# Graph attention kernel: scratch buffers of the prologue regrouped, with the query and key bias columns loaded from their own DRAM tensor

A Trainium2 kernel in raw Bass, reviewed for correctness before it was run.

## The reference

~~~python
import numpy as np
import jax
import jax.numpy as jnp
def _softmax(x, axis=-1):
    return jax.nn.softmax(x, axis=axis)
def _gelu(x):
    return jax.nn.gelu(x, approximate=True)
def _silu(x):
    return jax.nn.silu(x)
def _sigmoid(x):
    return jax.nn.sigmoid(x)
def _layernorm(x, axis=-1, eps=1e-05):
    m = jnp.mean(x, axis=axis, keepdims=True)
    v = jnp.var(x, axis=axis, keepdims=True)
    return (x - m) / jnp.sqrt(v + eps)
def _scatter_add(tgt, idx, src, axis=0):
    return tgt.at[idx].add(src)
def _segment_sum(src, seg, n):
    return jax.ops.segment_sum(src, seg, n)
kernel_name = 'mk_adj_preln_d1_adj_r2_1bc152'
def setup_inputs(seed: int=0):
    np.random.seed(seed)
    _w = jnp.asarray
    def _rec_inputs():
        import jax
        import jax.numpy as jnp
        _gk = jax.random.key(seed)
        x = -0.0002928 + 1 * jax.random.normal(jax.random.fold_in(_gk, 1), (4096, 256), jnp.float32)
        _w = (1.0 + jnp.arange(4096, dtype=jnp.float32)) ** (-0.5)
        _w = _w / _w.mean()
        _pij = jnp.clip(0.00195312 * _w[:, None] * _w[None, :], 0.0, 1.0)
        _a = jax.random.uniform(jax.random.fold_in(_gk, 2), (4096, 4096)) < _pij
        _a = jnp.logical_or(_a, jnp.swapaxes(_a, -1, -2))
        _a = jnp.logical_or(_a, jnp.eye(4096, dtype=bool))
        _af = _a.astype(jnp.float32)
        _af = _af * jax.random.uniform(jax.random.fold_in(_gk, 3), (4096, 4096), jnp.float32, 0.05, 5.41998)
        adj = _af
        return (x, adj)
    x, adj = _rec_inputs()
    def _L0_gnn_setup():
        import jax, jax.numpy as jnp
        import numpy as np
        N = 4096
        D = 256
        key = jax.random.key(seed)
        ks = jax.random.split(key, 6)
        s = 1.0 / np.sqrt(D)
        return {'x': jax.random.normal(ks[0], (N, D), jnp.float32), 'spatial_encoding': jax.random.normal(ks[1], (N, N), jnp.float32), 'edge_encoding': jax.random.normal(ks[2], (N, N), jnp.float32), 'Wq': jax.random.normal(ks[3], (D, D), jnp.float32) * s, 'bq': jnp.zeros((D,), jnp.float32), 'Wk': jax.random.normal(ks[4], (D, D), jnp.float32) * s, 'bk': jnp.zeros((D,), jnp.float32), 'Wv': jax.random.normal(ks[5], (D, D), jnp.float32) * s, 'bv': jnp.zeros((D,), jnp.float32)}
    _L0_gnn_all = _L0_gnn_setup()
    _L0_gnn_in = {k: v for k, v in _L0_gnn_all.items() if k in ('Wq', 'bq', 'Wk', 'bk', 'Wv', 'bv')}
    del _L0_gnn_all
    return {'x': x, 'adj': adj, 'L0_gnn_Wq': _L0_gnn_in['Wq'], 'L0_gnn_bq': _L0_gnn_in['bq'], 'L0_gnn_Wk': _L0_gnn_in['Wk'], 'L0_gnn_bk': _L0_gnn_in['bk'], 'L0_gnn_Wv': _L0_gnn_in['Wv'], 'L0_gnn_bv': _L0_gnn_in['bv']}
def reference(x, adj, L0_gnn_Wq, L0_gnn_bq, L0_gnn_Wk, L0_gnn_bk, L0_gnn_Wv, L0_gnn_bv):
    import jax
    import jax.numpy as jnp
    def _L0_gnn_ref(x, spatial_encoding, edge_encoding, Wq, bq, Wk, bk, Wv, bv):
        import jax, jax.numpy as jnp
        import numpy as np
        N = 4096
        D = 256
        q = x @ Wq.T + bq
        k = x @ Wk.T + bk
        v = x @ Wv.T + bv
        scale = 1.0 / jnp.sqrt(jnp.asarray(q.shape[-1], q.dtype))
        a = q @ k.T * scale + spatial_encoding + edge_encoding
        attn = jax.nn.softmax(a, axis=-1)
        return attn @ v
    h = jnp.maximum(_layernorm(x, axis=-1), 0.0)
    x = x + _L0_gnn_ref(h, adj, adj, L0_gnn_Wq, L0_gnn_bq, L0_gnn_Wk, L0_gnn_bk, L0_gnn_Wv, L0_gnn_bv)
    return x
_drawn_inputs = setup_inputs
def setup_inputs(seed=0):
    import zlib
    import numpy as np
    out = dict(_drawn_inputs(seed))
    spreads = {'L0_gnn_bq': (0.0, 0.71), 'L0_gnn_bk': (0.0, 0.8), 'L0_gnn_bv': (0.0, 0.1)}
    factors = {}
    for name, (base, spread) in spreads.items():
        noise = np.random.default_rng([zlib.crc32(name.encode()), seed]).standard_normal(out[name].shape)
        drawn = base * np.exp(spread * noise) if base else spread * noise
        out[name] = jnp.asarray(drawn.astype(out[name].dtype))
    for name, factor in factors.items():
        out[name] = (out[name] * factor).astype(out[name].dtype)
    return out
~~~

## The kernel before

This version failed with a data race:

~~~text
RaceCondition: Single-core race (core 0)
WRITE(ones) without proper synchronization with prior op WRITE(x_rows) that updates x_tile_loaded0 to 16, but this WRITE only waited on x_tile_loaded0 >= 0. The prior op is SDMA packets on HWDGE queue of SP (qSPDynamicHW) engines 0,1,2,3,4,5,6,7,8,9,10,11,12,13,14,15 (#0 on engine 0).
Prior Instruction I-52 :  SP DMACopy out=[dt.float32@x_rows_set:[[2048, 128], [1, 256]]] in=[dt.float32@in_x_set:[[1024, 128], [1, 256]]] queue=qSPDynamicHW mode=Copy oob_is_err=True cce_op=AluOpType.bypass single_packet=False ant_dge_precooked=True  update:S[x_tile_loaded0]+=16
Current Instruction I-637 :  PL Memset out=[dt.float32@ones_set:[[128, 128], [1, 128]]] mode=Const constant=1065353216 
~~~

~~~python
import concourse.bass as bass
from concourse import mybir
from contextlib import ExitStack
def graph_attention_kernel(nc, x_groups, adj_units, w_pack, bv, out):
    f32 = mybir.dt.float32
    f32r = mybir.dt.float32r
    ALU = mybir.AluOpType
    ACT = mybir.ActivationFunctionType
    AX = mybir.AxisListType
    P = 128
    D = 256
    DB = D // P
    GROUPS, _, GT, _ = x_groups.shape
    TILES = GROUPS * GT
    BLOCKS, UNITS = adj_units.shape[0], adj_units.shape[1]
    QB = adj_units.shape[4]
    QS = QB // P
    KT = adj_units.shape[3]
    BANK = KT * QB
    STEPS = BLOCKS * UNITS
    LAG = UNITS + 4
    RING = 23
    PB = 3
    FIRST = UNITS
    EPS = 1e-5
    QSCALE = 0.5 * float(D) ** -0.5
    WB = 2 * DB * D + DB * D
    VW = D + 2
    ctx = ExitStack()
    with ctx:
        def sb(name, shape, dt=f32, within=ctx):
            return within.enter_context(nc.sbuf_tensor(name, shape, dt))
        def sem(name):
            return ctx.enter_context(nc.semaphore(name))
        hT = sb("hT", [P, 2, DB, TILES * P], f32r)
        v = sb("v", [P, TILES, D + VW], f32r)
        qhl = sb("qhl", [P, 2, 2, DB, QB], f32r)
        G = sb("G", [P, 2, DB, D], f32r)
        ident = sb("ident", [P, P])
        bv_rows = sb("bv_rows", [P, D])
        acc = sb("acc", [P, BANK])
        row_max = sb("row_max", [P, QS])
        row_shift = sb("row_shift", [P, QS])
        max_rows = sb("max_rows", [P, QS, P])
        m_row = sb("m_row", [P, 2, QB])
        row_terms = sb("row_terms", [P, TILES])
        query_bias = sb("query_bias", [P, DB])
        term_bias = sb("term_bias", [P, 1])
        inv_sum = sb("inv_sum", [P, QS])
        ring_a = sb("ring_a", [P, FIRST, BANK])
        with ExitStack() as early:
            wqk = sb("wqk", [P, 2, 2, DB, D], f32r, early)
            w_all = sb("w_all", [P, WB * 1 + DB + 2 * DB], f32, early)
            ones = sb("ones", [P, P], f32, early)
            bias_products = sb("bias_products", [P, DB], f32, early)
        ring_b = sb("ring_b", [P, RING - FIRST, BANK])
        with ExitStack() as prelude:
            x_rows = sb("x_rows", [P, 2, GT, D], f32, prelude)
            wv_T = sb("wv_T", [P, 2, DB, VW], f32r, prelude)
            stats = sb("stats", [P, GT, 6], f32, prelude)
            mean_var = sb("mean_var", [P, 2, GT, 2], f32, prelude)
            var_eps = sb("var_eps", [P, GT], f32, prelude)
            minus_half = sb("minus_half", [P, GT], f32, prelude)
            rstd = sb("rstd", [P, 2, GT], f32, prelude)
        p_hi = sb("p_hi", [P, PB, KT, QB], f32r)
        p_lo = sb("p_lo", [P, PB, KT, QB], f32r)
        x_res = sb("x_res", [P, QS, D])
        ps = ctx.enter_context(nc.psum_tensor("ps", [P, 8, BANK], f32))
        S_BANK, E_BANK, O_BANK, A_BANK, X_BANK = 0, 2, 4, 6, 7
        HT_BANK, V_BANKS = 2, (4, 6)
        wqk_nat = w_all[:, 0:2 * DB * D].rearrange("p (w o i) -> p w o i", w=2, o=DB)
        wv_nat = w_all[:, 2 * DB * D:WB].rearrange("p (i o) -> p i o", i=DB)
        bq_col = w_all[:, WB:WB + DB]
        bk_pair = w_all[:, WB + DB:WB + 3 * DB].rearrange("p (k n) -> p k n", k=DB)
        def slot(s):
            n = s % RING
            return ring_a[:, n, :] if n < FIRST else ring_b[:, n - FIRST, :]
        def slot_tiles(s):
            return slot(s).rearrange("p (k q) -> p k q", k=KT)
        def bank_tiles(n):
            return ps[:, n, :].rearrange("p (k q) -> p k q", k=KT)
        s_wqk = sem("wq_wk_loaded")
        s_wv = sem("wv_biases_loaded")
        s_bv = sem("bv_loaded")
        s_x0 = [sem(f"x_tile_loaded{j}") for j in range(GT)]
        s_x = [sem(f"x_rows_loaded{b}") for b in range(2)]
        s_adj = [sem(f"adj_loaded{n}") for n in range(RING)]
        s_xr = sem("x_res_loaded")
        s_out = sem("out_stored")
        s_zero = sem("ident_zeroed")
        s_ident = sem("ident_made")
        s_const = sem("constants_made")
        s_nhi = sem("wq_wk_hi_written")
        s_nlo = sem("wq_wk_lo_written")
        s_whi = sem("wv_hi_written")
        s_wlo = sem("wv_lo_written")
        s_bb = sem("bias_products_ready")
        s_g = sem("G_done")
        s_ghi = sem("G_hi_written")
        s_glo = sem("G_lo_written")
        s_bmm = sem("bias_terms_done")
        s_uhi = sem("wq_bk_hi_written")
        s_ulo = sem("wq_bk_lo_written")
        s_stat = sem("bn_stats_done")
        s_mv = sem("mean_var_ready")
        s_ve = sem("var_eps_ready")
        s_rstd = sem("rstd_ready")
        s_norm = sem("x_normalized")
        s_ht = sem("h_transposed")
        s_hhi = sem("h_hi_written")
        s_hlo = sem("h_lo_written")
        s_vmm = sem("v_projected")
        s_vhi = sem("v_hi_written")
        s_vlo = sem("v_lo_written")
        s_qmm = sem("q_projected")
        s_qhi = sem("q_hi_written")
        s_qlo = sem("q_lo_written")
        s_score = sem("scores_done")
        s_add = sem("logits_written")
        s_acc = sem("running_max_written")
        s_turn = sem("max_turned")
        s_red = sem("row_max_reduced")
        s_shift = sem("row_max_shifted")
        s_rows = sem("row_max_spread")
        s_bcast = sem("row_max_broadcast")
        s_m = sem("row_max_in_rows")
        s_sub = sem("max_subtracted")
        s_exp = sem("exp_written")
        s_phi = sem("p_hi_written")
        s_plo = sem("p_lo_written")
        s_pv = sem("pv_done")
        s_inv = sem("inv_sum_ready")
        s_xb = sem("x_res_biased")
        s_fin = sem("result_ready")
        block = ctx.enter_context(nc.Block())
        @block.sync
        def _(sp):
            def load_adj(s):
                if s >= RING:
                    sp.wait_ge(s_exp, s - RING + 1)
                sp.dma_start(slot(s), adj_units[s // UNITS, s % UNITS].rearrange("p k q -> p (k q)"))\
                    .then_inc(s_adj[s % RING], 16)
            def load_x(g):
                if g >= 2:
                    sp.wait_ge(s_ht, DB * (g - 2) + DB)
                sp.dma_start(x_rows[:, g % 2], x_groups[g]).then_inc(s_x[g % 2], 16)
            def load_x_res(b):
                if b > 0:
                    sp.wait_ge(s_out, 16 * b)
                sp.dma_start(x_res[:, :, :], x_groups[b * QS // GT, :, b * QS % GT:b * QS % GT + QS])\
                    .then_inc(s_xr, 16)
            def store(b):
                sp.wait_ge(s_fin, b + 1)
                sp.dma_start(out[b], x_res[:, :, :]).then_inc(s_out, 16)
            for j in range(2):
                sp.dma_start(x_rows[:, 0, j], x_groups[0, :, j]).then_inc(s_x0[j], 16)
            sp.dma_start(w_all[:, 0:2 * DB * D], w_pack[:, 0:2 * DB * D]).then_inc(s_wqk, 16)
            for j in range(2, GT):
                sp.dma_start(x_rows[:, 0, j], x_groups[0, :, j]).then_inc(s_x0[j], 16)
            sp.dma_start(w_all[:, 2 * DB * D:], w_pack[:, 2 * DB * D:]).then_inc(s_wv, 16)
            load_x(1)
            sp.dma_start(bv_rows[:, :], bass.AP(bv.tensor, 0, [[0, P], [1, D]])).then_inc(s_bv, 16)
            for s in range(2):
                load_adj(s)
            for g in range(2, GROUPS):
                load_x(g)
                load_adj(2 * g - 2)
                load_adj(2 * g - 1)
            for s in range(2 * GROUPS - 2, FIRST):
                load_adj(s)
            sp.wait_ge(s_ulo, 1)
            sp.wait_ge(s_glo, 1)
            sp.wait_ge(s_bmm, 1)
            for s in range(FIRST, RING):
                load_adj(s)
            for s in range(RING, STEPS):
                load_adj(s)
                b, u = s // UNITS, s % UNITS
                if b >= 3 and u == 4:
                    store(b - 3)
                if b >= 2 and u == 5:
                    if b == 2:
                        sp.wait_ge(s_vmm, TILES // 2)
                    load_x_res(b - 2)
            for b in range(BLOCKS - 3, BLOCKS):
                store(b)
                if b + 1 < BLOCKS:
                    load_x_res(b + 1)
            sp.wait_ge(s_out, 16 * BLOCKS)
        @block.gpsimd
        def _(pool):
            nc.gpsimd.memset(ident[:, :], 0.0).then_inc(s_zero, 1)
            pool.wait_ge(s_zero, 1)
            nc.gpsimd.affine_select(out=ident[:, :], in_=ident[:, :], compare_op=ALU.not_equal, fill=1.0,
                                    base=0, pattern=[[-1, P]], channel_multiplier=1).then_inc(s_ident, 1)
            nc.gpsimd.memset(minus_half[:, :], -0.5)
            nc.gpsimd.memset(ones[:, :], 1.0)
            nc.gpsimd.memset(v[:, :, D:VW].bitcast(f32), 1.0).then_inc(s_const, 1)
            pool.wait_ge(s_const, 1)
            def make_rstd(g):
                pool.wait_ge(s_mv, g + 1)
                nc.gpsimd.tensor_scalar(var_eps[:, :], mean_var[:, g % 2, :, 1], EPS, 1.0, ALU.add, ALU.mult)\
                    .then_inc(s_ve, 1)
                pool.wait_ge(s_ve, g + 1)
                nc.gpsimd.tensor_tensor(rstd[:, g % 2], var_eps[:, :], minus_half[:, :], ALU.pow).then_inc(s_rstd, 1)
            def normalize(g):
                pool.wait_ge(s_rstd, g + 1)
                for j in range(GT):
                    last = nc.gpsimd.tensor_scalar(x_rows[:, g % 2, j], x_rows[:, g % 2, j],
                                                   mean_var[:, g % 2, j, 0:1], rstd[:, g % 2, j:j + 1],
                                                   ALU.subtract, ALU.mult)
                last.then_inc(s_norm, 1)
            make_rstd(0)
            for g in range(1, GROUPS):
                make_rstd(g)
                normalize(g)
            pool.wait_ge(s_bv, 16)
            for w in range(STEPS):
                b, u = w // UNITS, w % UNITS
                if u == 0:
                    pool.wait_ge(s_m, b + 1)
                m = m_row[:, b % 2].rearrange("p (one q) -> p one q", one=1).broadcast_to([P, KT, QB])
                nc.gpsimd.tensor_tensor(slot_tiles(w), slot_tiles(w), m, ALU.subtract).then_inc(s_sub, 1)
                if u == UNITS - 4:
                    pool.wait_ge(s_xr, 16 * (b + 1))
                    at = bv_rows[:, :].rearrange("p (one d) -> p one d", one=1).broadcast_to([P, QS, D])
                    nc.gpsimd.tensor_tensor(x_res[:, :, :], x_res[:, :, :], at, ALU.add).then_inc(s_xb, 1)
        @block.tensor
        def _(pe):
            pe.wait_ge(s_ident, 1)
            def transpose_h(g):
                pe.wait_ge(s_norm, g + 1)
                for ib in range(DB):
                    if g > 0:
                        pe.wait_ge(s_hlo, DB * (g - 1) + ib + 1)
                    for j in range(GT):
                        last = nc.tensor.transpose(ps[:, HT_BANK + ib, j * P:(j + 1) * P],
                                                   x_rows[:, g % 2, j, ib * P:(ib + 1) * P], ident[:, :])
                    last.then_inc(s_ht, 1)
            def split_product(dst, lhs, rhs):
                n = 0
                for ib in range(DB):
                    for a, c in ((0, 0), (0, 1), (1, 0)):
                        last = nc.tensor.matmul(dst, lhs(a, ib), rhs(c, ib), start=(n == 0), stop=(n == 3 * DB - 1))
                        n += 1
                return last
            def multiply_weights():
                pe.wait_ge(s_nlo, 2)
                for m in range(DB):
                    last = split_product(ps[:, V_BANKS[1], m * D:(m + 1) * D],
                                         lambda a, ob: wqk[:, 0, a, ob, m * P:(m + 1) * P],
                                         lambda a, ob: wqk[:, 1, a, ob, :])
                last.then_inc(s_g, 1)
                pe.wait_ge(s_bb, 1)
                for m in range(DB):
                    for ob in range(DB):
                        nc.tensor.matmul(ps[:, V_BANKS[0], 2 * m:2 * m + 2], wqk_nat[:, 0, ob, m * P:(m + 1) * P],
                                         bk_pair[:, ob, :], start=(ob == 0), stop=(ob == DB - 1))
                for m in range(DB):
                    for ob in range(DB):
                        nc.tensor.matmul(ps[:, V_BANKS[0], 2 * DB + m:2 * DB + m + 1],
                                         wqk_nat[:, 1, ob, m * P:(m + 1) * P],
                                         bq_col[:, ob:ob + 1], start=(ob == 0), stop=(ob == DB - 1))
                for ob in range(DB):
                    last = nc.tensor.matmul(ps[:, V_BANKS[0], 3 * DB:3 * DB + 1], ones[:, :],
                                            bias_products[:, ob:ob + 1], start=(ob == 0), stop=(ob == DB - 1))
                last.then_inc(s_bmm, 1)
            def project_q(b):
                if b == 1:
                    pe.wait_ge(s_qlo, 1)
                if b >= 2:
                    pe.wait_ge(s_red, b - 1)
                for ob in range(DB):
                    last = split_product(ps[:, X_BANK, ob * QB:(ob + 1) * QB],
                                         lambda a, ib: G[:, a, ib, ob * P:(ob + 1) * P],
                                         lambda a, ib: hT[:, a, ib, b * QB:(b + 1) * QB])
                last.then_inc(s_qmm, 1)
            def project_v(g, pair):
                if g > 0:
                    pe.wait_ge(s_vlo, 2 * (g - 1) + pair + 1)
                for n in range(2):
                    t = GT * g + 2 * pair + n
                    last = split_product(ps[:, V_BANKS[pair] + n, 0:VW],
                                         lambda a, ib: hT[:, a, ib, t * P:(t + 1) * P],
                                         lambda c, ib: wv_T[:, c, ib, :])
                last.then_inc(s_vmm, 1)
            def scores(s):
                b, u = s // UNITS, s % UNITS
                if u == 0:
                    pe.wait_ge(s_qlo, b + 1)
                if s >= 2:
                    pe.wait_ge(s_add, s - 1)
                for k in range(KT):
                    at = (KT * u + k) * P
                    last = split_product(ps[:, S_BANK + s % 2, k * QB:(k + 1) * QB],
                                         lambda a, ib: hT[:, a, ib, at:at + P],
                                         lambda c, ib: qhl[:, b % 2, c, ib, :])
                last.then_inc(s_score, 1)
            def turn_max(b):
                pe.wait_ge(s_acc, b + 1)
                if b + 1 < BLOCKS:
                    pe.wait_ge(s_qlo, b + 2)
                for i in range(QS):
                    for k in range(KT):
                        last = nc.tensor.transpose(ps[:, X_BANK, (i * KT + k) * P:(i * KT + k + 1) * P],
                                                   acc[:, k * QB + i * P:k * QB + (i + 1) * P], ident[:, :])
                last.then_inc(s_turn, 1)
            def spread_max(b):
                pe.wait_ge(s_rows, b + 1)
                for i in range(QS):
                    last = nc.tensor.transpose(ps[:, X_BANK, i * P:(i + 1) * P], max_rows[:, i, :], ident[:, :])
                last.then_inc(s_bcast, 1)
            def weigh_values(w):
                b, u = w // UNITS, w % UNITS
                if u == 0 and b > 0:
                    pe.wait_ge(s_fin, b)
                pe.wait_ge(s_plo, w + 1)
                for k in range(KT):
                    n = KT * u + k
                    for i in range(QS):
                        hi = p_hi[:, w % PB, k, i * P:(i + 1) * P]
                        lo = p_lo[:, w % PB, k, i * P:(i + 1) * P]
                        nc.tensor.matmul(ps[:, O_BANK + i, 0:VW], hi, v[:, n, 0:VW], start=(n == 0), stop=False)
                        nc.tensor.matmul(ps[:, O_BANK + i, 0:D], hi, v[:, n, VW:VW + D], start=False, stop=False)
                        last = nc.tensor.matmul(ps[:, O_BANK + i, 0:VW], lo, v[:, n, 0:VW], start=False,
                                                stop=(n == TILES - 1))
                last.then_inc(s_pv, 1)
            multiply_weights()
            transpose_h(0)
            pe.wait_ge(s_glo, 1)
            pe.wait_ge(s_hlo, DB)
            project_q(0)
            project_q(1)
            pe.wait_ge(s_ulo, 1)
            for g in range(GROUPS):
                if g + 1 < GROUPS:
                    transpose_h(g + 1)
                if g > 0:
                    pe.wait_ge(s_hlo, DB * g + DB)
                project_v(g, 0)
                scores(2 * g)
                if g == 0:
                    pe.wait_ge(s_qlo, 2)
                project_v(g, 1)
                scores(2 * g + 1)
            pe.wait_ge(s_vlo, 2 * GROUPS)
            for s in range(FIRST, STEPS + LAG):
                b, u = s // UNITS, s % UNITS
                if s < STEPS:
                    scores(s)
                if u == 0 and b <= BLOCKS:
                    turn_max(b - 1)
                if u == 1 and b <= BLOCKS:
                    spread_max(b - 1)
                if u == UNITS // 2 and b + 1 < BLOCKS:
                    project_q(b + 1)
                if s >= LAG:
                    weigh_values(s - LAG)
        @block.scalar
        def _(act):
            act.wait_ge(s_wqk, 16)
            for w in range(2):
                nc.scalar.copy(wqk[:, w, 0], wqk_nat[:, w]).then_inc(s_nhi, 1)
            def h_hi(g):
                for ib in range(DB):
                    act.wait_ge(s_ht, DB * g + ib + 1)
                    nc.scalar.activation(hT[:, 0, ib, g * GT * P:(g + 1) * GT * P], ps[:, HT_BANK + ib, :],
                                         ACT.Relu).then_inc(s_hhi, 1)
            def q_hi(b):
                act.wait_ge(s_qmm, b + 1)
                if b >= 2:
                    act.wait_ge(s_score, UNITS * (b - 1))
                for ob in range(DB):
                    nc.scalar.activation(qhl[:, b % 2, 0, ob, :], ps[:, X_BANK, ob * QB:(ob + 1) * QB], ACT.Identity,
                                         bias=query_bias[:, ob:ob + 1]).then_inc(s_qhi, 1)
            def v_hi(g, pair):
                act.wait_ge(s_vmm, 2 * g + pair + 1)
                t = GT * g + 2 * pair
                at = ps[:, V_BANKS[pair]:V_BANKS[pair] + 2, :]
                nc.scalar.copy(v[:, t:t + 2, 0:D], at[:, :, 0:D])
                nc.scalar.activation(row_terms[:, t:t + 2], at[:, :, D], ACT.Identity, bias=term_bias[:, :],
                                     scale=QSCALE).then_inc(s_vhi, 1)
            act.wait_ge(s_wv, 16)
            nc.scalar.copy(wv_T[:, 0, :, 0:D], wv_nat).then_inc(s_whi, 1)
            act.wait_ge(s_g, 1)
            nc.scalar.mul(G[:, 0], ps[:, V_BANKS[1], :].rearrange("p (i o) -> p i o", i=DB), QSCALE).then_inc(s_ghi, 1)
            act.wait_ge(s_bmm, 1)
            nc.scalar.copy(wv_T[:, 0, :, D:VW], ps[:, V_BANKS[0], 0:2 * DB].rearrange("p (i n) -> p i n", n=2))
            nc.scalar.mul(query_bias[:, :], ps[:, V_BANKS[0], 2 * DB:3 * DB], QSCALE)
            nc.scalar.mul(term_bias[:, :], ps[:, V_BANKS[0], 3 * DB:3 * DB + 1], QSCALE).then_inc(s_uhi, 1)
            h_hi(0)
            act.wait_ge(s_uhi, 1)
            q_hi(0)
            q_hi(1)
            for g in range(GROUPS):
                if g + 1 < GROUPS:
                    h_hi(g + 1)
                v_hi(g, 0)
                v_hi(g, 1)
            def exponential(w):
                act.wait_ge(s_sub, w + 1)
                if w >= 2:
                    act.wait_ge(s_plo, w - 1)
                nc.scalar.activation(ps[:, E_BANK + w % 2, :], slot(w), ACT.Exp, scale=2.0).then_inc(s_exp, 1)
            def write_p_hi(w):
                act.wait_ge(s_exp, w + 1)
                if w >= PB:
                    act.wait_ge(s_pv, w - PB + 1)
                nc.scalar.copy(p_hi[:, w % PB], bank_tiles(E_BANK + w % 2)).then_inc(s_phi, 1)
            def keep_max(b):
                act.wait_ge(s_bcast, b + 1)
                nc.scalar.copy(m_row[:, b % 2], ps[:, X_BANK, 0:QB]).then_inc(s_m, 1)
            for s in range(FIRST, STEPS + LAG):
                b, u = s // UNITS, s % UNITS
                if LAG - 1 <= s < STEPS + LAG - 1:
                    write_p_hi(s - LAG + 1)
                if u == 1 and b <= BLOCKS:
                    keep_max(b - 1)
                if LAG - 2 <= s < STEPS + LAG - 2:
                    exponential(s - LAG + 2)
                if u == UNITS // 2 and b + 1 < BLOCKS:
                    q_hi(b + 1)
        @block.vector
        def _(dve):
            def group_stats(g):
                for j in range(GT):
                    if g == 0:
                        dve.wait_ge(s_x0[j], 16)
                    elif j == 0:
                        dve.wait_ge(s_x[g % 2], 16 * ((g + 1) // 2) if g % 2 else 16 * (g // 2))
                    nc.vector.bn_stats(stats[:, j], x_rows[:, g % 2, j]).then_inc(s_stat, 1)
                dve.wait_ge(s_stat, GT * g + GT)
                for j in range(GT):
                    last = nc.vector.bn_aggr(mean_var[:, g % 2, j], stats[:, j])
                last.then_inc(s_mv, 1)
            def h_lo(g):
                for ib in range(DB):
                    dve.wait_ge(s_hhi, DB * g + ib + 1)
                    hi, lo = (hT[:, a, ib, g * GT * P:(g + 1) * GT * P] for a in range(2))
                    nc.vector.scalar_tensor_tensor(lo, ps[:, HT_BANK + ib, :], 0.0, hi.bitcast(f32), ALU.max,
                                                   ALU.subtract).then_inc(s_hlo, 1)
            def q_lo(b):
                for ob in range(DB):
                    dve.wait_ge(s_qhi, DB * b + ob + 1)
                    last = nc.vector.scalar_tensor_tensor(qhl[:, b % 2, 1, ob, :],
                                                          ps[:, X_BANK, ob * QB:(ob + 1) * QB],
                                                          query_bias[:, ob:ob + 1], qhl[:, b % 2, 0, ob, :].bitcast(f32),
                                                          ALU.add, ALU.subtract)
                last.then_inc(s_qlo, 1)
            def v_lo(g, pair):
                dve.wait_ge(s_vhi, 2 * g + pair + 1)
                t = GT * g + 2 * pair
                nc.vector.tensor_tensor(v[:, t:t + 2, VW:VW + D], ps[:, V_BANKS[pair]:V_BANKS[pair] + 2, 0:D],
                                        v[:, t:t + 2, 0:D].bitcast(f32), ALU.subtract).then_inc(s_vlo, 1)
            def add_adj(s):
                dve.wait_ge(s_score, s + 1)
                dve.wait_ge(s_adj[s % RING], 16 * (s // RING + 1))
                nc.vector.tensor_tensor(slot(s), ps[:, S_BANK + s % 2, :], slot(s), ALU.add).then_inc(s_add, 1)
            def running_max(s):
                b, u = s // UNITS, s % UNITS
                if u == 0:
                    return
                dve.wait_ge(s_add, s + 1)
                if u == UNITS - 1 and b > 0:
                    dve.wait_ge(s_turn, b)
                kept = acc[:, :] if b == 0 else ps[:, A_BANK, :]
                first = slot(s - 1) if u == 1 else kept
                to = acc[:, :] if u == UNITS - 1 else kept
                last = nc.vector.tensor_tensor(to, first, slot(s), ALU.max)
                if u == UNITS - 1:
                    last.then_inc(s_acc, 1)
            def reduce_max(b):
                dve.wait_ge(s_turn, b + 1)
                nc.vector.tensor_reduce(out=row_max[:, :], in_=ps[:, X_BANK, :].rearrange("p (i k) -> p i k", i=QS),
                                        axis=AX.X, op=ALU.max).then_inc(s_red, 1)
                term = row_terms[:, QS * b:QS * b + QS]
                dve.wait_ge(s_red, b + 1)
                nc.vector.tensor_tensor(row_shift[:, :], row_max[:, :], term, ALU.add).then_inc(s_shift, 1)
                dve.wait_ge(s_shift, b + 1)
                wide = [a.rearrange("p (i one) -> p i one", one=1).broadcast_to([P, QS, P])
                        for a in (row_shift[:, :], term)]
                nc.vector.tensor_tensor(max_rows[:, :, :], wide[0], wide[1], ALU.subtract).then_inc(s_rows, 1)
            def write_p_lo(w):
                dve.wait_ge(s_phi, w + 1)
                nc.vector.tensor_tensor(p_lo[:, w % PB], bank_tiles(E_BANK + w % 2), p_hi[:, w % PB].bitcast(f32),
                                        ALU.subtract).then_inc(s_plo, 1)
            def finish(b):
                dve.wait_ge(s_pv, UNITS * (b + 1))
                nc.vector.reciprocal(inv_sum[:, :], ps[:, O_BANK:O_BANK + QS, D]).then_inc(s_inv, 1)
                dve.wait_ge(s_inv, b + 1)
                dve.wait_ge(s_xb, b + 1)
                for i in range(QS):
                    last = nc.vector.scalar_tensor_tensor(x_res[:, i], ps[:, O_BANK + i, 0:D], inv_sum[:, i:i + 1],
                                                          x_res[:, i], ALU.mult, ALU.add)
                last.then_inc(s_fin, 1)
            group_stats(0)
            for w in range(2):
                dve.wait_ge(s_nhi, w + 1)
                nc.vector.tensor_tensor(wqk[:, w, 1], wqk_nat[:, w], wqk[:, w, 0].bitcast(f32),
                                        ALU.subtract).then_inc(s_nlo, 1)
            dve.wait_ge(s_rstd, 1)
            for j in range(GT):
                last = nc.vector.tensor_scalar(x_rows[:, 0, j], x_rows[:, 0, j], mean_var[:, 0, j, 0:1],
                                               rstd[:, 0, j:j + 1], ALU.subtract, ALU.mult)
            last.then_inc(s_norm, 1)
            dve.wait_ge(s_wv, 16)
            nc.vector.tensor_tensor(bias_products[:, :], bq_col, bk_pair[:, :, 0], ALU.mult).then_inc(s_bb, 1)
            dve.wait_ge(s_whi, 1)
            nc.vector.tensor_tensor(wv_T[:, 1, :, 0:D], wv_nat, wv_T[:, 0, :, 0:D].bitcast(f32),
                                    ALU.subtract).then_inc(s_wlo, 1)
            group_stats(1)
            dve.wait_ge(s_ghi, 1)
            nc.vector.scalar_tensor_tensor(G[:, 1], ps[:, V_BANKS[1], :].rearrange("p (i o) -> p i o", i=DB), QSCALE,
                                           G[:, 0].bitcast(f32), ALU.mult, ALU.subtract).then_inc(s_glo, 1)
            h_lo(0)
            dve.wait_ge(s_uhi, 1)
            nc.vector.tensor_tensor(wv_T[:, 1, :, D:VW], ps[:, V_BANKS[0], 0:2 * DB].rearrange("p (i n) -> p i n", n=2),
                                    wv_T[:, 0, :, D:VW].bitcast(f32), ALU.subtract).then_inc(s_ulo, 1)
            q_lo(0)
            q_lo(1)
            for g in range(GROUPS):
                if g + 1 < GROUPS:
                    h_lo(g + 1)
                if g > 0:
                    add_adj(2 * g - 1)
                if g + 2 < GROUPS:
                    group_stats(g + 2)
                v_lo(g, 0)
                if g > 0:
                    running_max(2 * g - 1)
                add_adj(2 * g)
                v_lo(g, 1)
                running_max(2 * g)
            add_adj(FIRST - 1)
            for s in range(FIRST, STEPS + LAG + 1):
                b, u = s // UNITS, s % UNITS
                if s - LAG >= UNITS and (s - LAG) % UNITS == 0:
                    finish((s - LAG) // UNITS - 1)
                if s - 1 < STEPS:
                    running_max(s - 1)
                if u == 1 and b <= BLOCKS:
                    reduce_max(b - 1)
                if LAG - 1 <= s < STEPS + LAG - 1:
                    write_p_lo(s - LAG + 1)
                if s < STEPS:
                    add_adj(s)
                if u == UNITS // 2 and b + 1 < BLOCKS:
                    q_lo(b + 1)
def kernel(**inputs):
    import numpy as np
    import concourse.bacc as bacc
    from concourse.bass_utils import run_bass_kernel_spmd
    P, QB, KT, GT = 128, 256, 2, 4
    x = np.asarray(inputs["x"])
    adj = np.asarray(inputs["adj"])
    n, d = x.shape
    wq, wk, wv = (np.asarray(inputs[f"L0_gnn_W{c}"]) for c in "qkv")
    bq, bk, bv = (np.asarray(inputs[f"L0_gnn_b{c}"]) for c in "qkv")
    def halves(a):
        return a.reshape(d // P, P, -1).transpose(1, 0, 2).reshape(P, -1)
    pad = np.zeros((P, d // P, 2), np.float32)
    pad[:, :, 0] = bk.reshape(d // P, P).T
    arrays = {
        "in_x": np.ascontiguousarray(x.reshape(-1, GT, P, d).transpose(0, 2, 1, 3)),
        "in_adj": np.ascontiguousarray(
            adj.reshape(n // QB, QB, n // (KT * P), KT, P).transpose(0, 2, 4, 3, 1)),
        "in_w": np.ascontiguousarray(np.concatenate(
            [halves(wq), halves(wk), halves(wv.T), bq.reshape(d // P, P).T, pad.reshape(P, -1)], axis=1)),
        "in_bv": np.ascontiguousarray(bv),
    }
    nc = bacc.Bacc("TRN2", target_bir_lowering=False, num_devices=1)
    args = [nc.dram_tensor(k, a.shape, mybir.dt.from_np(a.dtype), kind="ExternalInput").ap()
            for k, a in arrays.items()]
    out = nc.dram_tensor("out", [n // QB, P, QB // P, d], mybir.dt.float32, kind="ExternalOutput").ap()
    graph_attention_kernel(nc, *args, out)
    result = run_bass_kernel_spmd(nc, [arrays], core_ids=[0])
    return result.results[0]["out"].transpose(0, 2, 1, 3).reshape(n, d)
~~~

## The change

The change makes the first scratch group (`wqk`, `w_all`) exactly as large as the ring slots that later take its place, so nothing in it reaches into the memory of `x_rows`. The bias columns, `ones` and `bias_products` move to the second scratch group, whose memory later serves `p_hi`, `p_lo` and `x_res`. The bias columns now come from a separate packed input with its own load and semaphore `s_bc`. The vector engine waits for that load before it forms the bias products.

~~~diff
--- before.py
+++ after.py
@@ -1,8 +1,8 @@
 import concourse.bass as bass
 from concourse import mybir
 from contextlib import ExitStack
-def graph_attention_kernel(nc, x_groups, adj_units, w_pack, bv, out):
+def graph_attention_kernel(nc, x_groups, adj_units, w_pack, b_pack, bv, out):
     f32 = mybir.dt.float32
     f32r = mybir.dt.float32r
     ALU = mybir.AluOpType
     ACT = mybir.ActivationFunctionType
@@ -49,11 +49,9 @@
         inv_sum = sb("inv_sum", [P, QS])
         ring_a = sb("ring_a", [P, FIRST, BANK])
         with ExitStack() as early:
             wqk = sb("wqk", [P, 2, 2, DB, D], f32r, early)
-            w_all = sb("w_all", [P, WB * 1 + DB + 2 * DB], f32, early)
-            ones = sb("ones", [P, P], f32, early)
-            bias_products = sb("bias_products", [P, DB], f32, early)
+            w_all = sb("w_all", [P, WB], f32, early)
         ring_b = sb("ring_b", [P, RING - FIRST, BANK])
         with ExitStack() as prelude:
             x_rows = sb("x_rows", [P, 2, GT, D], f32, prelude)
             wv_T = sb("wv_T", [P, 2, DB, VW], f32r, prelude)
@@ -61,18 +59,21 @@
             mean_var = sb("mean_var", [P, 2, GT, 2], f32, prelude)
             var_eps = sb("var_eps", [P, GT], f32, prelude)
             minus_half = sb("minus_half", [P, GT], f32, prelude)
             rstd = sb("rstd", [P, 2, GT], f32, prelude)
+            bias_cols = sb("bias_cols", [P, 3 * DB], f32, prelude)
+            ones = sb("ones", [P, P], f32, prelude)
+            bias_products = sb("bias_products", [P, DB], f32, prelude)
         p_hi = sb("p_hi", [P, PB, KT, QB], f32r)
         p_lo = sb("p_lo", [P, PB, KT, QB], f32r)
         x_res = sb("x_res", [P, QS, D])
         ps = ctx.enter_context(nc.psum_tensor("ps", [P, 8, BANK], f32))
         S_BANK, E_BANK, O_BANK, A_BANK, X_BANK = 0, 2, 4, 6, 7
         HT_BANK, V_BANKS = 2, (4, 6)
         wqk_nat = w_all[:, 0:2 * DB * D].rearrange("p (w o i) -> p w o i", w=2, o=DB)
         wv_nat = w_all[:, 2 * DB * D:WB].rearrange("p (i o) -> p i o", i=DB)
-        bq_col = w_all[:, WB:WB + DB]
-        bk_pair = w_all[:, WB + DB:WB + 3 * DB].rearrange("p (k n) -> p k n", k=DB)
+        bq_col = bias_cols[:, 0:DB]
+        bk_pair = bias_cols[:, DB:3 * DB].rearrange("p (k n) -> p k n", k=DB)
         def slot(s):
             n = s % RING
             return ring_a[:, n, :] if n < FIRST else ring_b[:, n - FIRST, :]
         def slot_tiles(s):
@@ -81,8 +82,9 @@
             return ps[:, n, :].rearrange("p (k q) -> p k q", k=KT)
         s_wqk = sem("wq_wk_loaded")
         s_wv = sem("wv_biases_loaded")
         s_bv = sem("bv_loaded")
+        s_bc = sem("bias_columns_loaded")
         s_x0 = [sem(f"x_tile_loaded{j}") for j in range(GT)]
         s_x = [sem(f"x_rows_loaded{b}") for b in range(2)]
         s_adj = [sem(f"adj_loaded{n}") for n in range(RING)]
         s_xr = sem("x_res_loaded")
@@ -156,9 +158,10 @@
                 sp.dma_start(x_rows[:, 0, j], x_groups[0, :, j]).then_inc(s_x0[j], 16)
             sp.dma_start(w_all[:, 0:2 * DB * D], w_pack[:, 0:2 * DB * D]).then_inc(s_wqk, 16)
             for j in range(2, GT):
                 sp.dma_start(x_rows[:, 0, j], x_groups[0, :, j]).then_inc(s_x0[j], 16)
-            sp.dma_start(w_all[:, 2 * DB * D:], w_pack[:, 2 * DB * D:]).then_inc(s_wv, 16)
+            sp.dma_start(w_all[:, 2 * DB * D:], w_pack[:, 2 * DB * D:WB]).then_inc(s_wv, 16)
+            sp.dma_start(bias_cols[:, :], b_pack).then_inc(s_bc, 16)
             load_x(1)
             sp.dma_start(bv_rows[:, :], bass.AP(bv.tensor, 0, [[0, P], [1, D]])).then_inc(s_bv, 16)
             for s in range(2):
                 load_adj(s)
@@ -502,9 +505,9 @@
             for j in range(GT):
                 last = nc.vector.tensor_scalar(x_rows[:, 0, j], x_rows[:, 0, j], mean_var[:, 0, j, 0:1],
                                                rstd[:, 0, j:j + 1], ALU.subtract, ALU.mult)
             last.then_inc(s_norm, 1)
-            dve.wait_ge(s_wv, 16)
+            dve.wait_ge(s_bc, 16)
             nc.vector.tensor_tensor(bias_products[:, :], bq_col, bk_pair[:, :, 0], ALU.mult).then_inc(s_bb, 1)
             dve.wait_ge(s_whi, 1)
             nc.vector.tensor_tensor(wv_T[:, 1, :, 0:D], wv_nat, wv_T[:, 0, :, 0:D].bitcast(f32),
                                     ALU.subtract).then_inc(s_wlo, 1)
@@ -564,9 +567,10 @@
         "in_x": np.ascontiguousarray(x.reshape(-1, GT, P, d).transpose(0, 2, 1, 3)),
         "in_adj": np.ascontiguousarray(
             adj.reshape(n // QB, QB, n // (KT * P), KT, P).transpose(0, 2, 4, 3, 1)),
         "in_w": np.ascontiguousarray(np.concatenate(
-            [halves(wq), halves(wk), halves(wv.T), bq.reshape(d // P, P).T, pad.reshape(P, -1)], axis=1)),
+            [halves(wq), halves(wk), halves(wv.T)], axis=1)),
+        "in_b": np.ascontiguousarray(np.concatenate([bq.reshape(d // P, P).T, pad.reshape(P, -1)], axis=1)),
         "in_bv": np.ascontiguousarray(bv),
     }
     nc = bacc.Bacc("TRN2", target_bir_lowering=False, num_devices=1)
     args = [nc.dram_tensor(k, a.shape, mybir.dt.from_np(a.dtype), kind="ExternalInput").ap()
~~~

## The check

The check is the build for the chip, then a run in the instruction-level simulator with its race detector on. The run must end, and the outputs must be finite and agree with the reference within bounds. The ways it can end:

A. it passes
B. a data race: two accesses to the same memory (SBUF, PSUM or DRAM) that nothing orders, a PSUM bank conflict among them
C. a semaphore race: a wait that different increments can meet, or an increment or clear that is not ordered with a wait and can change what the wait sees
D. deadlock or hang: instructions wait on each other for ever, whether the build finds the cycle, the simulator stops, or the run times out
E. NaN or inf turns up in an output or on the way
F. wrong values: finite, but they differ from the reference by more than the check allows
G. a read of memory that was never written or still holds another tile's data, or an access out of bounds
H. the build refuses the kernel: no space, an operand or instruction that the hardware rules do not allow, or a check of the builder such as low-precision accumulation
I. the chip stops the program with an error

## The review, before the run

Sizes below are bytes per partition. The shapes give UNITS=16, BLOCKS=16, STEPS=256, GROUPS=8, TILES=32, RING=23, FIRST=16, LAG=20.

**Scratch overlap.** `wqk` takes 8192 and `w_all` 1536·4 = 6144, together 14336. `ring_b` is 7·2048 = 14336. The first group now ends where `ring_b` ends, so `ones` no longer lies over `x_rows`. The second group is about 13.1 KB, inside the 14336 of `p_hi`, `p_lo` and `x_res`. Peak use stays near 212 KB, as in the version that already built.

**New load.** `bias_cols` is [128, 6], and `in_b` has 2 + 4 columns. The dict order matches the new argument order. DVE waits `s_bc`; PE reads the columns after `s_bb`. DVE no longer waits `s_wv`, but it reads `wv_nat` after `s_whi`, and ACT raised that after its own `s_wv` wait. `ones` reaches PE through `s_const`, `s_rstd` and `s_bb`. Safe.

**Reuse of the first group.** Slots 16 to 22 are loaded after `s_ulo`, `s_glo` and `s_bmm`. These cover every PE, ACT and DVE access to `wqk` and `w_all`.

**Reuse of the second group.** The first `p_hi` write follows `s_exp`, `s_sub`, `s_m` and `s_bcast`, so it comes after all transposes of `x_rows`. `p_lo` lies over `wv_T`, whose last reader precedes `s_vlo` = 16.

**PSUM.**
- Banks 4 and 6 pass from weight products to V projections under `s_ulo` and `s_glo`, and bank 7 from query projections to V projections under `s_qlo`.
- `project_q(2)` waits only `s_red`, but `scores(24)` before it needs `s_add` ≥ 23. `add_adj(22)` follows `write_p_lo(0)`, which follows `s_m`, so `keep_max(0)` has finished with bank 7.
- `q_lo` for one `ob` can read bank 7 while `q_hi` reads the other half. The Trainium skill's PSUM page counts two engines reading one bank and quadrant together as a collision. Both accesses are reads, so a data-race detector is unlikely to stop there.

**Semaphores.** `s_norm` has two producers. The Pool increment for group 1 follows `s_mv` ≥ 2, which DVE raises after its own `s_norm` increment. `s_x` values 16, 32, … match the waits for both parities.

**Prologue progress.** `load_x(g)` waits for transposes of group g−2. These need only loads already issued. No cycle found.

**Steady state: adjacency ring against the `x_res` load.** This deserves the least trust.
- SP issues `load_x_res(b - 2)` under `if b >= 2 and u == 5`, so `load_x_res(0)` comes after `load_adj(37)`.
- `sp.wait_ge(s_exp, s - RING + 1)` makes `load_adj(36)` need `s_exp` ≥ 14 and `load_adj(37)` need ≥ 15.
- `exponential(w)` waits `s_sub` ≥ w + 1, so `s_exp` = 14 needs Pool's subtraction of w = 13.
- Pool, after subtracting w = 12, meets `if u == UNITS - 4:` and then `pool.wait_ge(s_xr, 16 * (b + 1))`, which is 16. It cannot reach w = 13 until `load_x_res(0)` lands.
- `s_xr` has no other producer. `s_sub` and `s_exp` stop at 13, `load_adj(35)` is the last load to go, and SP waits at `load_adj(36)`.

The cycle is SP → `s_exp` → ACT → `s_sub` → Pool → `s_xr` → SP. It depends on no timing. With this SP order, RING ≥ 25 or the bias addition at u ≥ 14 would open it. Neither line is in the diff. The earlier version was stopped at the `ones` memset near the start, so its failure says nothing about this point.

Everything up to that point appears ordered. A race on the `x_res` memory cannot occur first, since that load is never issued. Values and final stores are not reached.

Chances: A 3%, B 6%, C 2%, D 85%, E 1%, F 1%, G 1%, H 1%, I 0%.

Forecast: D

## The result

The version failed with a data race.

~~~text
PsumBankConflict: PSUM bank conflict (core 0): DVE READ(ps) and the earlier Activation READ(ps) both use PSUM bank 7, partitions 0-31, and nothing orders them: the earlier instruction is Activation instruction #11 and engine DVE is only synchronized with Activation instructions through #10. Two engines may not access one 2048-byte PSUM bank within the same 32-partition quadrant at the same time, reads included and whether or not their bytes overlap (here partitions 0-127 on Activation and 0-127 on DVE): the bank is one single-ported RAM per partition and the hardware does not arbitrate. On trn2 the NEFF runs to completion and NRT reports TRAINIUM_NC_ERROR_TYPE_PSUM_COLLISION (NRT_EXEC_COMPLETED_WITH_ERR, code 1004), a colliding read can return corrupted data and a colliding Activation or DVE write is mostly dropped; measured for every pairing of a PE write, an Activation read or write and a DVE read or write in one block, clean across quadrants and across banks. Order the two with a semaphore wait, or put them on different banks. (neuron-cc's scheduler fences such pairs, in a pass concourse does not run; Tile serializes the accesses to each PSUM bank.)
Prior Instruction I-8399 : ACT Activation out=[dt.float32r@qhl_set+256:[[2048, 128], [1, 256]]] in=[dt.float32@ps_set+3840:[[4096, 128], [1, 256]], dt.float32@query_bias_set+1:[[2, 128], [1, 1]], 1, 0] func=ActivationFunctionType.Identity  update:S[q_hi_written]++1
Current Instruction I-10145 : DVE TensorScalarPtr wait:S[q_hi_written]>=1 out=[dt.float32r@qhl_set+512:[[2048, 128], [1, 256]]] in=[dt.float32@ps_set+3584:[[4096, 128], [1, 256]], dt.float32@query_bias_set:[[2, 128], [1, 1]], dt.float32@qhl_set:[[2048, 128], [1, 256]]] op0=AluOpType.add reverse0=False op1=AluOpType.subtract reverse1=False apply_transpose=False is_tensor_scalar_addr=False is_scalar_tensor_tensor=True is_tensor_tensor_scan=False negate_second_output=False 
~~~

## The repair

A later version passed the same check. Against the failing version:

~~~diff
--- before.py
+++ after.py
@@ -176,19 +176,17 @@
             sp.wait_ge(s_bmm, 1)
             for s in range(FIRST, RING):
                 load_adj(s)
-            for s in range(RING, STEPS):
-                load_adj(s)
-                b, u = s // UNITS, s % UNITS
-                if b >= 3 and u == 4:
-                    store(b - 3)
-                if b >= 2 and u == 5:
-                    if b == 2:
+            for s in range(RING, STEPS + UNITS):
+                if s < STEPS:
+                    load_adj(s)
+                b, u = (s - RING) // UNITS, (s - RING) % UNITS
+                if b >= 1 and u == 2:
+                    store(b - 1)
+                if u == 4:
+                    if b == 0:
                         sp.wait_ge(s_vmm, TILES // 2)
-                    load_x_res(b - 2)
-            for b in range(BLOCKS - 3, BLOCKS):
-                store(b)
-                if b + 1 < BLOCKS:
-                    load_x_res(b + 1)
+                    load_x_res(b)
+            store(BLOCKS - 1)
             sp.wait_ge(s_out, 16 * BLOCKS)
         @block.gpsimd
         def _(pool):
@@ -443,8 +441,8 @@
                     nc.vector.scalar_tensor_tensor(lo, ps[:, HT_BANK + ib, :], 0.0, hi.bitcast(f32), ALU.max,
                                                    ALU.subtract).then_inc(s_hlo, 1)
             def q_lo(b):
+                dve.wait_ge(s_qhi, DB * b + DB)
                 for ob in range(DB):
-                    dve.wait_ge(s_qhi, DB * b + ob + 1)
                     last = nc.vector.scalar_tensor_tensor(qhl[:, b % 2, 1, ob, :],
                                                           ps[:, X_BANK, ob * QB:(ob + 1) * QB],
                                                           query_bias[:, ob:ob + 1], qhl[:, b % 2, 0, ob, :].bitcast(f32),
~~~

## Which parts matter

Each of these was run through the same check:

- only the part of the repair at lines 179 to 191 (from `for s in range(RING, STEPS):`) of the failing version: failed with a data race, as before
- only the part of the repair at lines 446 to 447 (from `for ob in range(DB):`) of the failing version: deadlocked ("DeadlockException: Deadlock detected! / simulate(): machine quiescent with 53 timeline(s) still parked — deadlock: /   core 0 I-10463: parked on SemWait { wait: SyncWait { sync_type: semaphore, id: 174, ant_name: Some("p_hi_written"), wait_mode: sem_ge_imm, wait_value: Some(14), wait_reg: None }, receive_overhead_ns: 7 }")

## Why

**The fault.** Both halves of the query projection lie in one PSUM bank, X_BANK = 7, and two engines read that bank with only a per-half handshake.

On the scalar engine, `q_hi` runs two activations. Each reads `ps[:, X_BANK, ob * QB:(ob + 1) * QB]` and ends with `.then_inc(s_qhi, 1)`. On the vector engine, `q_lo` does `dve.wait_ge(s_qhi, DB * b + ob + 1)` inside its own `ob` loop. For b = 0, ob = 0 that is a wait for 1, which the first activation alone satisfies. The second activation may still be reading the other half of bank 7.

**The message matches by arithmetic.**
- One bank holds 512 fp32 values, so bank 7 starts at element 3584.
- The activation reads at `ps_set+3840` = 3584 + 256, which is ob = 1. It writes `qhl_set+256`, the high part of ob = 1 for b = 0.
- The vector instruction reads at `ps_set+3584`, ob = 0. It waits `S[q_hi_written]>=1` and writes `qhl_set+512`, the low part of ob = 0.
- Scalar instructions in code order: two `wqk` copies, one `wv_T` copy, the `G` multiply, three under `s_bmm`, two in `h_hi(0)`, then `q_hi(0)`. Counted from one, its halves are #10 and #11, the two numbers in the message.

The bytes are disjoint and both accesses are reads. The conflict is over the bank.

`h_lo` also waits per `ib`, but there each `ib` has its own bank (`HT_BANK + ib`). The pattern is sound there and unsound in `q_lo`.

**The change did not introduce this.** Neither `q_hi` nor `q_lo` is in its diff. The earlier version stopped at the `ones` memset; this version got past it and the older fault showed.

**What repairs it.** `dve.wait_ge(s_qhi, DB * b + DB)` before the loop replaces the wait inside it. Each `q_hi` adds DB = 2, so the vector engine starts only after both scalar reads of that block are complete. This orders the accesses, so it is a cure and does not merely silence the check.

**A second, hidden fault.** The run with only the `q_lo` lines passed the race and deadlocked. The SP rewrite alone left the data race. Both parts are needed to pass; only the `q_lo` part concerns the reported message.

The code gives this cycle:
- On SP, `load_adj(36)` stands before `load_x_res(0)`, which follows `load_adj(37)`. `load_adj(36)` waits `s_exp` ≥ 36 − 23 + 1 = 14.
- On Pool, the wait on `s_xr` ≥ 16 stands after the subtraction for w = 12 and before that for w = 13.
- ACT therefore stops after 13 exponentials, and SP never reaches the load that Pool waits for.

The one parked wait shown, `p_hi_written` at 14, fits: it is `write_p_lo(13)`, and `s_phi` stops at 13.

The repair issues `load_x_res(b)` when (s − RING) reaches u = 4. For b = 0 that follows `load_adj(27)`, which needs `s_exp` ≥ 5, well before Pool's wait. The store moves to u = 2 of the next block, ahead of the load that reuses `x_res`.

**Not settled.** Only one of the 53 parked timelines is printed, so the full cycle rests on reading the code. No run shows what values the race would have produced.

## On a chip

Yes, for the bank conflict: the Trainium skill's PSUM page reports that a ScalarE read overlapping a VectorE read in one bank and quadrant raised `PSUM_COLLISION` on every execute measured, even with disjoint columns, and that colliding readers mostly got wrong data. The harm needs the two reads to overlap in time, which this code permits; no chip run of this kernel is shown. The hidden deadlock does not depend on timing by the code, so it should hang a chip as well.

## The review in hindsight

The review found the fault and then dismissed it. It wrote that `q_lo` "for one `ob` can read bank 7 while `q_hi` reads the other half", cited the PSUM page for reads colliding, and concluded: "Both accesses are reads, so a data-race detector is unlikely to stop there." That last step was assumed. The check as stated counts an unordered PSUM bank conflict among the data races, and the cited page includes reads against reads. The later line "Everything up to that point appears ordered" contradicts the finding.

The deadlock it forecast is real. The run with only the `q_lo` repair deadlocked with a parked wait that fits its count of 13 exponentials. What it missed is that the bank conflict counts as a failure, and that it comes first. `q_lo(0)` runs in the prologue, before any exponential, while the deadlock needs 13 of them. Once the conflict is counted as a race, these positions put B ahead of D.

## What to carry to other kernels

When two engines read one PSUM bank in the same 32-partition quadrant, order the accesses by bank and quadrant and not by columns: a semaphore step per half leaves a conflict open when both halves lie in one bank and quadrant. Treat read against read like any other pair there. When a repair moves an early failure out of the way, check the code behind it afresh, since faults it hid can follow one another. With several real faults in hand, decide the first by which one the run reaches first, following each engine's order and the waits between engines.
